# Early-row schedule that uses below-diagonal blocks for both layers at once, with whole-block loads, merged input loads and a later bias load

A Trainium2 kernel in raw Bass, reviewed for correctness before it was run.

## The reference

~~~python
import numpy as np
import jax
import jax.numpy as jnp
def _softmax(x, axis=-1):
    return jax.nn.softmax(x, axis=axis)
def _gelu(x):
    return jax.nn.gelu(x, approximate=True)
def _silu(x):
    return jax.nn.silu(x)
def _sigmoid(x):
    return jax.nn.sigmoid(x)
def _layernorm(x, axis=-1, eps=1e-05):
    m = jnp.mean(x, axis=axis, keepdims=True)
    v = jnp.var(x, axis=axis, keepdims=True)
    return (x - m) / jnp.sqrt(v + eps)
def _scatter_add(tgt, idx, src, axis=0):
    return tgt.at[idx].add(src)
def _segment_sum(src, seg, n):
    return jax.ops.segment_sum(src, seg, n)
kernel_name = 'mk_adj_preln_d2_adj_r2_2010b6'
def setup_inputs(seed: int=0):
    np.random.seed(seed)
    _w = jnp.asarray
    def _rec_inputs():
        import jax
        import jax.numpy as jnp
        _gk = jax.random.key(seed)
        x = -0.000929 + 1 * jax.random.normal(jax.random.fold_in(_gk, 1), (8192, 64), jnp.float32)
        _a = jax.random.bernoulli(jax.random.fold_in(_gk, 2), 0.000244141, (8192, 8192))
        _a = jnp.logical_or(_a, jnp.swapaxes(_a, -1, -2))
        _a = jnp.logical_or(_a, jnp.eye(8192, dtype=bool))
        _af = _a.astype(jnp.float32)
        _af = _af * jax.random.uniform(jax.random.fold_in(_gk, 3), (8192, 8192), jnp.float32, 0.05, 1)
        adj = _af
        return (x, adj)
    x, adj = _rec_inputs()
    def _L0_gnn_setup():
        import jax, jax.numpy as jnp
        import numpy as np
        P_DROP = 0.1
        key = jax.random.key(seed)
        k1, k2, k3 = jax.random.split(key, 3)
        N, D = (8192, 64)
        x = jax.random.normal(k1, (N, D), dtype=jnp.float32)
        adj = jax.random.uniform(k2, (N, N), dtype=jnp.float32)
        u = jax.random.uniform(k3, (N, D), dtype=jnp.float32)
        return {'x': x, 'adj': adj, 'u': u}
    _L0_gnn_all = _L0_gnn_setup()
    _L0_gnn_in = {k: v for k, v in _L0_gnn_all.items() if k in ('u',)}
    del _L0_gnn_all
    def _L1_gnn_setup():
        import jax, jax.numpy as jnp
        import numpy as np
        N = 8192
        F_IN = 64
        F_OUT = 64
        key = jax.random.key(seed)
        k1, k2, k3 = jax.random.split(key, 3)
        inp = jax.random.normal(k1, (N, F_IN), dtype=jnp.float32)
        adj = jax.random.uniform(k2, (N, N), dtype=jnp.float32)
        limit = np.sqrt(6.0 / (F_IN + F_OUT)).astype(np.float32)
        W = jax.random.uniform(k3, (F_IN, F_OUT), dtype=jnp.float32, minval=-limit, maxval=limit)
        b = jnp.zeros((F_OUT,), dtype=jnp.float32)
        return {'input': inp, 'adj': adj, 'W': W, 'b': b}
    _L1_gnn_all = _L1_gnn_setup()
    _L1_gnn_in = {k: v for k, v in _L1_gnn_all.items() if k in ('W', 'b')}
    del _L1_gnn_all
    return {'x': x, 'adj': adj, 'L0_gnn_u': _L0_gnn_in['u'], 'L1_gnn_W': _L1_gnn_in['W'], 'L1_gnn_b': _L1_gnn_in['b']}
def reference(x, adj, L0_gnn_u, L1_gnn_W, L1_gnn_b):
    import jax
    import jax.numpy as jnp
    def _L0_gnn_ref(x, adj, u):
        import jax, jax.numpy as jnp
        import numpy as np
        P_DROP = 0.1
        keep = (u >= P_DROP).astype(x.dtype)
        x_drop = x * keep / (1.0 - P_DROP)
        return jnp.matmul(adj, x_drop)
    def _L1_gnn_ref(input, adj, W, b):
        import jax, jax.numpy as jnp
        import numpy as np
        N = 8192
        F_IN = 64
        F_OUT = 64
        h = input @ W
        out = adj @ h + b
        return out
    h = jnp.maximum(_layernorm(x, axis=-1), 0.0)
    x = x + _L0_gnn_ref(h, adj, L0_gnn_u)
    h = jnp.maximum(_layernorm(x, axis=-1), 0.0)
    x = x + _L1_gnn_ref(h, adj, L1_gnn_W, L1_gnn_b)
    return x
_drawn_inputs = setup_inputs
def setup_inputs(seed=0):
    import zlib
    import numpy as np
    out = dict(_drawn_inputs(seed))
    spreads = {'L1_gnn_b': (0.0, 0.1)}
    factors = {}
    for name, (base, spread) in spreads.items():
        noise = np.random.default_rng([zlib.crc32(name.encode()), seed]).standard_normal(out[name].shape)
        drawn = base * np.exp(spread * noise) if base else spread * noise
        out[name] = jnp.asarray(drawn.astype(out[name].dtype))
    for name, factor in factors.items():
        out[name] = (out[name] * factor).astype(out[name].dtype)
    return out
~~~

## The kernel before

This version passed the check below.

~~~python
import concourse.bass as bass
from concourse import mybir
from contextlib import ExitStack
P = 128
N = 8192
D = 64
BLK = 512
BLOCKS = N // BLK
TILES = BLK // P
PARTS = 2
PART_TILES = TILES // PARTS
PAIRS = BLOCKS // 2
KEPT = 3
SLOTS = 33
SUM_BANKS = 4
STEP, BLOCK_LOAD, ROW_LEAD = 0.858, 2.545, 10.0
GROUPS = [(0, 1), (1, 2)] + [(k, k + 2) for k in range(2, BLOCKS, 2)]
GROUP_OF = {k: g for g, (k0, k1) in enumerate(GROUPS) for k in range(k0, k1)}
DROP = 0.1
EPS = 1e-05
class Item:
    def __init__(self, kind, blocks, k, row=None):
        self.kind, self.blocks, self.k, self.row = kind, blocks, k, row
        self.steps = 2 if kind == "one" else 4
        self.sum = None
class Sum:
    def __init__(self, p, half, n):
        self.p, self.half, self.first = p, half, n
def stays(i, k):
    return k <= i // 2 * 2 + 1 + KEPT
def merged(queues, lead):
    total = sum(t.steps * STEP for q in queues for t in q)
    done, now, out = [0] * len(queues), 0.0, []
    while any(d < len(q) for d, q in zip(done, queues)):
        best = None
        for n, q in enumerate(queues):
            if done[n] == len(q):
                continue
            at = (done[n] + 0.5) / len(q)
            if n == len(queues) - 1:
                if now < lead and any(d < len(r) for d, r in zip(done[:-1], queues)):
                    continue
                at = (lead + (total - lead) * at) / total
            if best is None or at < best[0]:
                best = (at, n)
        t = queues[best[1]][done[best[1]]]
        done[best[1]] += 1
        out.append(t)
        now += t.steps * STEP
    return out
def order_of_items():
    items, waiting = [], []
    for s in range(BLOCKS + 1):
        ones, both, late = [], [], []
        k = s - 1
        if s < BLOCKS:
            far = [j for j in range(s, BLOCKS) if not stays(s, j)]
            near = [j for j in range(s, BLOCKS) if stays(s, j)]
            ones = [Item("one", [(s, j)], j, s) for j in (near + far if s == 0 else far + near[::-1])]
            both = [Item("both", [(s, j)], j, s) for j in range(s - 1)]
        if s:
            if k % 2 == 0:
                other = ones.pop(0)
                late.append(Item("mix", [(k, k), other.blocks[0]], k, s))
            for p in range(PAIRS - 1, -1, -1):
                if 2 * p + 1 <= k:
                    t = Item("pair", [(2 * p, k), (2 * p + 1, k)], k)
                    if stays(2 * p, k):
                        late.append(t)
                    else:
                        waiting.append((s + (s < BLOCKS), t))
        again = [t for at, t in waiting if at <= s]
        if s < BLOCKS:
            spare = 2 * STEP * (BLOCKS + s) + 4 * STEP * len(late)
            again = again[:max(0, int((0.97 * spare - BLOCKS * BLOCK_LOAD) / (2 * BLOCK_LOAD - 4 * STEP * 0.97)))]
        waiting = [w for w in waiting if w[1] not in again]
        if s == BLOCKS:
            items += [t for t in again if t.k < k] + late + [t for t in again if t.k == k]
        else:
            if s:
                late.append(Item("both", [(s, k)], k, s))
            items += merged([both, ones, again, late], ROW_LEAD)
    assert not waiting
    return items
def plan():
    items = order_of_items()
    uses = {}
    for n, t in enumerate(items):
        t.n = n
        for b in t.blocks:
            uses.setdefault(b, []).append(n)
    loads, held = [], {}
    for n, t in enumerate(items):
        t.loads = []
        for b in t.blocks:
            if b in held:
                t.loads.append(held.pop(b))
                continue
            after = [m for m in uses[b] if m > n]
            keep = t.kind != "pair" and after and stays(*b)
            parts = [{"block": b, "part": part, "item": n, "until": after[0] if keep else n} for part in range(PARTS)]
            if keep:
                held[b] = parts
            t.loads.append(parts)
        fresh = [parts for parts in t.loads if parts[0]["item"] == n]
        loads += [parts[part] for part in range(PARTS) for parts in fresh]
    free, holder, count = [-1.0] * SLOTS, [None] * SLOTS, [0] * SLOTS
    for load in loads:
        slot = min(range(SLOTS), key=lambda q: free[q])
        assert free[slot] < load["item"], "a block needs a slot that is still held"
        count[slot] += 1
        load["slot"], load["before"], load["arrived"] = slot, holder[slot], 16 * count[slot]
        holder[slot], free[slot] = load, load["until"] + load["part"] / PARTS
    row_items = {s: [[], []] for s in range(BLOCKS)}
    for n, t in enumerate(items):
        if t.row is not None:
            for half in range(2):
                if t.kind == "one" or (t.kind == "both" and half != t.row % 2) or (t.kind == "mix" and half == 1):
                    row_items[t.row][half].append(n)
    row_first = {s: [h[0] for h in halves] for s, halves in row_items.items()}
    row_last = {s: [h[-1] for h in halves] for s, halves in row_items.items()}
    sums, row_sum = [], {}
    for n, t in enumerate(items):
        if t.kind == "pair":
            t.sum = Sum(t.blocks[0][0] // 2, None, n)
            sums.append(t.sum)
        elif t.kind == "mix":
            t.sum = Sum(t.k // 2, 0, n)
            sums.append(t.sum)
        elif t.kind == "both":
            if t.row not in row_sum:
                row_sum[t.row] = Sum(t.row // 2, t.row % 2, n)
                sums.append(row_sum[t.row])
            t.sum = row_sum[t.row]
        if t.sum is not None:
            t.sum.last = n
    for index, q in enumerate(sorted(sums, key=lambda q: q.last)):
        q.index = index
    bank_free, bank_of = [-1] * SUM_BANKS, [None] * SUM_BANKS
    for q in sums:
        q.bank = min(range(SUM_BANKS), key=lambda b: bank_free[b])
        assert bank_free[q.bank] < q.first, "more open sums than banks"
        q.before = bank_of[q.bank]
        bank_free[q.bank], bank_of[q.bank] = q.last, q
    row_end = {max(last): s for s, last in row_last.items()}
    pair_end = {}
    for q in sums:
        pair_end[q.p] = max(pair_end.get(q.p, -1), q.last)
    finals = sorted(range(PAIRS), key=lambda p: pair_end[p])
    return items, loads, sums, row_first, row_last, row_end, pair_end, finals
def bass_gnn(nc, x, adj, u, w, b, out):
    f32 = mybir.dt.float32
    ALU, ACT, AX = mybir.AluOpType, mybir.ActivationFunctionType, mybir.AxisListType
    items, loads, sums, row_first, row_last, row_end, pair_end, finals = plan()
    closing = {q.last: q for q in sums}
    final_of = {p: n for n, p in enumerate(finals)}
    final_end = {pair_end[p]: p for p in finals}
    END = len(items)
    with ExitStack() as ctx:
        def sb(name, shape, dt=f32):
            return ctx.enter_context(nc.sbuf_tensor(name, shape, dt))
        def sem(name):
            return ctx.enter_context(nc.semaphore(name))
        blocks = sb("blocks", [P, SLOTS, PART_TILES * BLK])
        features = sb("features", [P, N // P, 2 * D])
        rows = sb("rows", [P, N // P, D])
        acc = sb("acc", [P, PAIRS, BLK])
        sums_sb = sb("sums_sb", [P, 2, BLK])
        fold = sb("fold", [P, D])
        pair_w = sb("pair_w", [P, 2 * D])
        bias = sb("bias", [P, D])
        eps = sb("eps", [P, 1])
        total = sb("total", [P, N // P])
        square = sb("square", [P, N // P])
        dev = sb("dev", [P, N // P])
        total2 = sb("total2", [P, TILES])
        square2 = sb("square2", [P, TILES])
        dev2 = sb("dev2", [P, TILES])
        centred2 = sb("centred2", [P, TILES, D])
        squares2 = sb("squares2", [P, TILES, D])
        u_sb = acc[:, :, :].rearrange("p a (t d) -> p (a t) d", d=D)
        centred = features[:, :, D:2 * D]
        x_squares = features[:, :, 0:D]
        row_sums = ctx.enter_context(nc.psum_tensor("row_sums", [P, 2, BLK], f32))
        turned = ctx.enter_context(nc.psum_tensor("turned", [P, 2, BLK], f32))
        banks = ctx.enter_context(nc.psum_tensor("banks", [P, SUM_BANKS, BLK], f32))
        block_arrived = [sem(f"block_arrived{n}") for n in range(SLOTS)]
        x_arrived = [sem(f"x_arrived{n}") for n in range(len(GROUPS))]
        u_arrived = [sem(f"u_arrived{n}") for n in range(len(GROUPS))]
        weights_arrived = sem("weights_arrived")
        cleared = sem("cleared")
        constants = sem("constants")
        warm = sem("warm")
        x_step = sem("x_step")
        x_centred = sem("x_centred")
        x_squared = sem("x_squared")
        x_summed = sem("x_summed")
        x_dev = sem("x_dev")
        x_scale = sem("x_scale")
        keep_ready = sem("keep_ready")
        keep_scaled = sem("keep_scaled")
        xd_ready = sem("xd_ready")
        acc_cleared = sem("acc_cleared")
        part_used = sem("part_used")
        row_copied = sem("row_copied")
        turned_ready = sem("turned_ready")
        turned_taken = sem("turned_taken")
        sum_added = sem("sum_added")
        h2_step = sem("h2_step")
        h2_summed = sem("h2_summed")
        h2_dev = sem("h2_dev")
        h2_ready = sem("h2_ready")
        biased = sem("biased")
        rows_ready = sem("rows_ready")
        stored = sem("stored")
        block = ctx.enter_context(nc.Block())
        def tiles_of(k):
            return slice(k * TILES, (k + 1) * TILES)
        def group_tiles(g):
            return slice(GROUPS[g][0] * TILES, GROUPS[g][1] * TILES)
        @block.sync
        def _(sp):
            for g in range(len(GROUPS)):
                t = group_tiles(g)
                sp.dma_start(rows[:, t, :], x[:, t, :]).then_inc(x_arrived[g], 16)
                sp.dma_start(u_sb[:, t, :], u[:, t, :]).then_inc(u_arrived[g], 16)
            for load in loads:
                before = load["before"]
                if before is not None:
                    sp.wait_ge(part_used, PARTS * before["until"] + before["part"] + 1)
                i, k = load["block"]
                sp.dma_start(blocks[:, load["slot"], :], adj[(i * BLOCKS + k) * PARTS + load["part"], :, :])\
                    .then_inc(block_arrived[load["slot"]], 16)
            for n, p in enumerate(finals):
                t = slice(2 * p * TILES, (2 * p + 2) * TILES)
                sp.wait_ge(rows_ready, n + 1)
                sp.wait_ge(turned_taken, BLOCKS + n + 1)
                sp.dma_start(out[:, t, :], rows[:, t, :]).then_inc(stored, 16)
            sp.wait_ge(stored, 16 * PAIRS)
        @block.gpsimd
        def _(pool):
            nc.gpsimd.memset(eps[:, :], EPS).then_inc(cleared, 1)
            nc.gpsimd.memset(fold[:, :], 0.0).then_inc(cleared, 1)
            nc.gpsimd.memset(pair_w[:, :], 0.0).then_inc(cleared, 1)
            pool.wait_ge(cleared, 3)
            nc.gpsimd.affine_select(out=fold[:, :], in_=fold[:, :], compare_op=ALU.not_equal, fill=1.0,
                                    base=0, pattern=[[-1, D]], channel_multiplier=1).then_inc(cleared, 1)
            pool.wait_ge(cleared, 4)
            nc.gpsimd.affine_select(out=fold[:, :], in_=fold[:, :], compare_op=ALU.not_equal, fill=1.0,
                                    base=-D, pattern=[[-1, D]], channel_multiplier=1).then_inc(constants, 1)
            pool.dma_start(pair_w[0:D, 0:D], w).then_inc(weights_arrived, 16)
            pool.dma_start(pair_w[D:P, D:2 * D], w).then_inc(weights_arrived, 16)
            pool.dma_start(bias[:, :], b.rearrange("(a n) -> a n", a=1).to_broadcast([P, D]))\
                .then_inc(weights_arrived, 16)
            for g, (k0, k1) in enumerate(GROUPS):
                t = group_tiles(g)
                pool.wait_ge(u_arrived[g], 16)
                nc.gpsimd.tensor_scalar(u_sb[:, t, :], u_sb[:, t, :], DROP, 1.0 / (1.0 - DROP),
                                        ALU.is_ge, ALU.mult).then_inc(keep_ready, 1)
                pool.wait_ge(keep_ready, g + 1)
                pool.wait_ge(x_scale, g + 1)
                shape = [P, (k1 - k0) * TILES, D]
                nc.gpsimd.tensor_tensor(u_sb[:, t, :], u_sb[:, t, :], square[:, t].unsqueeze(2).to_broadcast(shape),
                                        ALU.mult).then_inc(keep_scaled, 1)
            pool.wait_ge(xd_ready, len(GROUPS))
            nc.gpsimd.memset(acc[:, :, :], 0.0).then_inc(acc_cleared, 1)
        @block.scalar
        def _(act):
            def square_x(g):
                t = group_tiles(g)
                act.wait_ge(x_centred, g + 1)
                nc.scalar.activation(x_squares[:, t, :], centred[:, t, :], ACT.Square).then_inc(x_squared, 1)
            def deviation_x(g):
                t = group_tiles(g)
                act.wait_ge(x_summed, g + 1)
                nc.scalar.activation(dev[:, t], square[:, t], ACT.Sqrt, bias=eps[:, 0:1], scale=1.0 / D)\
                    .then_inc(x_dev, 1)
            act.wait_ge(cleared, 1)
            nc.scalar.activation(dev[:, 0:1], eps[:, 0:1], ACT.Sqrt).then_inc(warm, 1)
            act.wait_ge(warm, 1)
            for g in range(len(GROUPS)):
                square_x(g)
                deviation_x(g)
            for s in range(BLOCKS):
                act.wait_ge(part_used, PARTS * (max(row_last[s]) + 1))
                if s >= 2:
                    act.wait_ge(turned_ready, s - 1)
                nc.scalar.activation(sums_sb[:, s % 2, :], row_sums[:, s % 2, :], ACT.Copy).then_inc(row_copied, 1)
                act.wait_ge(h2_summed, s + 1)
                nc.scalar.activation(dev2[:, :], square2[:, :], ACT.Sqrt, bias=eps[:, 0:1], scale=1.0 / D)\
                    .then_inc(h2_dev, 1)
        @block.vector
        def _(dve):
            steps = [0]
            def link(instruction):
                steps[0] += 1
                instruction.then_inc(x_step, 1)
                dve.wait_ge(x_step, steps[0])
            def centre_x(g):
                t = group_tiles(g)
                shape = [P, t.stop - t.start, D]
                dve.wait_ge(x_arrived[g], 16)
                link(nc.vector.tensor_reduce(total[:, t], rows[:, t, :], AX.X, ALU.add))
                link(nc.vector.tensor_scalar(total[:, t], total[:, t], -1.0 / D, None, ALU.mult))
                nc.vector.tensor_tensor(centred[:, t, :], rows[:, t, :], total[:, t].unsqueeze(2).to_broadcast(shape),
                                        ALU.add).then_inc(x_centred, 1)
            def sum_squares_x(g):
                t = group_tiles(g)
                dve.wait_ge(x_squared, g + 1)
                nc.vector.tensor_reduce(square[:, t], x_squares[:, t, :], AX.X, ALU.add).then_inc(x_summed, 1)
            def scale_x(g):
                t = group_tiles(g)
                dve.wait_ge(x_dev, g + 1)
                nc.vector.reciprocal(square[:, t], dev[:, t]).then_inc(x_scale, 1)
            def drop_x(g):
                t = group_tiles(g)
                dve.wait_ge(keep_scaled, g + 1)
                nc.vector.scalar_tensor_tensor(out=features[:, t, 0:D], in0=centred[:, t, :], scalar=0.0,
                                               in1=u_sb[:, t, :], op0=ALU.max, op1=ALU.mult).then_inc(xd_ready, 1)
            h2_steps = [0]
            def link2(instruction):
                h2_steps[0] += 1
                instruction.then_inc(h2_step, 1)
                dve.wait_ge(h2_step, h2_steps[0])
            def row_of_layer_1(s):
                shape = [P, TILES, D]
                mine = rows[:, tiles_of(s), :]
                bank = turned[:, s % 2, 0:TILES * D].rearrange("p (t d) -> p t d", d=D)
                dve.wait_ge(turned_ready, s + 1)
                nc.vector.tensor_tensor(mine, mine, bank, ALU.add).then_inc(turned_taken, 1)
                dve.wait_ge(turned_taken, s + 1)
                link2(nc.vector.tensor_reduce(total2[:, :], mine, AX.X, ALU.add))
                link2(nc.vector.tensor_scalar(total2[:, :], total2[:, :], -1.0 / D, None, ALU.mult))
                link2(nc.vector.tensor_tensor(centred2[:, :, :], mine, total2[:, :].unsqueeze(2).to_broadcast(shape),
                                              ALU.add))
                link2(nc.vector.tensor_tensor(squares2[:, :, :], centred2[:, :, :], centred2[:, :, :], ALU.mult))
                nc.vector.tensor_reduce(square2[:, :], squares2[:, :, :], AX.X, ALU.add).then_inc(h2_summed, 1)
                if s == 0:
                    dve.wait_ge(weights_arrived, 48)
                nc.vector.tensor_tensor(mine, mine, bias[:, :].unsqueeze(1).to_broadcast(shape), ALU.add)\
                    .then_inc(biased, 1)
                dve.wait_ge(h2_dev, s + 1)
                link2(nc.vector.reciprocal(square2[:, :], dev2[:, :]))
                nc.vector.scalar_tensor_tensor(
                    out=features[:, tiles_of(s), D:2 * D], in0=centred2[:, :, :], scalar=0.0,
                    in1=square2[:, :].unsqueeze(2).to_broadcast(shape), op0=ALU.max, op1=ALU.mult)\
                    .then_inc(h2_ready, 1)
            def add_sum(q):
                at = slice(0, P) if q.half is None else slice(q.half * D, (q.half + 1) * D)
                dve.wait_ge(part_used, PARTS * (q.last + 1))
                if q.index == 0:
                    dve.wait_ge(acc_cleared, 1)
                else:
                    dve.wait_ge(sum_added, q.index)
                nc.vector.tensor_tensor(acc[at, q.p, :], acc[at, q.p, :], banks[at, q.bank, :], ALU.add)\
                    .then_inc(sum_added, 1)
            def pair_of_rows(p):
                n = final_of[p]
                mine = rows[:, 2 * p * TILES:(2 * p + 2) * TILES, :].rearrange("p (r t) d -> p r t d", r=2)
                bank = turned[:, n % 2, :].rearrange("p (t r d) -> p r t d", t=TILES, r=2)
                dve.wait_ge(turned_ready, BLOCKS + n + 1)
                if n == 0:
                    dve.wait_ge(biased, BLOCKS)
                nc.vector.tensor_tensor(mine[:, 0, :, :], mine[:, 0, :, :], bank[:, 0, :, :], ALU.add)\
                    .then_inc(rows_ready, 1)
                nc.vector.tensor_tensor(mine[:, 1, :, :], mine[:, 1, :, :], bank[:, 1, :, :], ALU.add)\
                    .then_inc(turned_taken, 1)
            for g in range(len(GROUPS) + 1):
                if g < len(GROUPS):
                    centre_x(g)
                if g:
                    scale_x(g - 1)
                if g < len(GROUPS):
                    sum_squares_x(g)
                if g:
                    drop_x(g - 1)
            for n in range(END + 2):
                if n in closing:
                    add_sum(closing[n])
                if n - 1 in row_end:
                    row_of_layer_1(row_end[n - 1])
                if n - 1 in final_end:
                    pair_of_rows(final_end[n - 1])
        @block.tensor
        def _(pe):
            def arrived(t, part):
                for parts in t.loads:
                    if parts[part]["item"] == t.n:
                        pe.wait_ge(block_arrived[parts[part]["slot"]], parts[part]["arrived"])
            def tile_of(parts, j):
                at = j % PART_TILES * BLK
                return blocks[:, parts[j // PART_TILES]["slot"], at:at + BLK]
            def layer_1(t, parts, j, half, first, last):
                s, k = t.row, parts[0]["block"][1]
                at = slice(half * D, (half + 1) * D)
                return nc.tensor.matmul(row_sums[at, s % 2, :], features[:, k * TILES + j, 0:D], tile_of(parts, j),
                                        start=first and t.n == row_first[s][half],
                                        stop=last and t.n == row_last[s][half])
            def layer_2(t, parts, j, half):
                at = slice(half * D, (half + 1) * D)
                return nc.tensor.matmul(banks[at, t.sum.bank, :], features[:, t.k * TILES + j, D:2 * D],
                                        tile_of(parts, j),
                                        start=t.n == t.sum.first and j == 0,
                                        stop=t.n == t.sum.last and j == TILES - 1)
            def multiply(t):
                s = t.row
                if s is not None and t.n == min(row_first[s]) and s >= 2:
                    pe.wait_ge(row_copied, s - 1)
                if s == 0:
                    pe.wait_ge(xd_ready, GROUP_OF[t.k] + 1)
                if t.sum is not None:
                    pe.wait_ge(h2_ready, t.k + 1)
                    if t.n == t.sum.first and t.sum.before is not None:
                        pe.wait_ge(sum_added, t.sum.before.index + 1)
                for part in range(PARTS):
                    arrived(t, part)
                    for j in range(part * PART_TILES, (part + 1) * PART_TILES):
                        if t.kind == "one":
                            done = layer_1(t, t.loads[0], j, j % 2, j < 2, j >= TILES - 2)
                        elif t.kind == "both":
                            layer_1(t, t.loads[0], j, 1 - s % 2, j == 0, j == TILES - 1)
                            done = layer_2(t, t.loads[0], j, s % 2)
                        elif t.kind == "pair":
                            layer_2(t, t.loads[0], j, 0)
                            done = layer_2(t, t.loads[1], j, 1)
                        else:
                            layer_2(t, t.loads[0], j, 0)
                            done = layer_1(t, t.loads[1], j, 1, j == 0, j == TILES - 1)
                    done.then_inc(part_used, 1)
            def turn_row(s):
                if s == 0:
                    pe.wait_ge(constants, 1)
                if s >= 2:
                    pe.wait_ge(turned_taken, s - 1)
                pe.wait_ge(row_copied, s + 1)
                for j in range(TILES):
                    for half in range(2):
                        at, nodes = slice(half * D, (half + 1) * D), j * P + half * D
                        done = nc.tensor.matmul(turned[at, s % 2, j * D:(j + 1) * D],
                                                sums_sb[:, s % 2, nodes:nodes + D], fold[:, :], start=True, stop=True)
                done.then_inc(turned_ready, 1)
            def turn_pair(p):
                n = final_of[p]
                if n == 0:
                    pe.wait_ge(weights_arrived, 48)
                pe.wait_ge(turned_taken, BLOCKS + n - 1)
                pe.wait_ge(sum_added, closing[pair_end[p]].index + 1)
                for j in range(TILES):
                    for half in range(2):
                        at, nodes = slice(half * D, (half + 1) * D), j * P + half * D
                        done = nc.tensor.matmul(turned[at, n % 2, j * P:(j + 1) * P],
                                                acc[:, p, nodes:nodes + D], pair_w[:, :], start=True, stop=True)
                done.then_inc(turned_ready, 1)
            for n in range(END + 2):
                if n < END:
                    multiply(items[n])
                if n - 1 in row_end:
                    turn_row(row_end[n - 1])
                if n - 1 in final_end:
                    turn_pair(final_end[n - 1])
def kernel(x, adj, L0_gnn_u, L1_gnn_W, L1_gnn_b):
    import numpy as np
    import concourse.bacc as bacc
    from concourse.bass_utils import run_bass_kernel_spmd
    def by_partition(a):
        return np.ascontiguousarray(np.asarray(a).reshape(N // P, P, D).transpose(1, 0, 2))
    blocks = np.ascontiguousarray(
        np.asarray(adj).reshape(BLOCKS, BLK, BLOCKS, PARTS, PART_TILES, P).transpose(0, 2, 3, 5, 4, 1)
    ).reshape(BLOCKS * BLOCKS * PARTS, P, PART_TILES * BLK)
    arrays = {"x": by_partition(x), "adj": blocks, "u": by_partition(L0_gnn_u),
              "w": np.ascontiguousarray(L1_gnn_W), "b": np.ascontiguousarray(L1_gnn_b)}
    nc = bacc.Bacc("TRN2", target_bir_lowering=False, num_devices=1)
    args = [nc.dram_tensor(f"in_{name}", a.shape, mybir.dt.from_np(a.dtype), kind="ExternalInput").ap()
            for name, a in arrays.items()]
    out = nc.dram_tensor("out", (P, N // P, D), mybir.dt.float32, kind="ExternalOutput").ap()
    bass_gnn(nc, *args, out)
    r = run_bass_kernel_spmd(nc, [{f"in_{name}": a for name, a in arrays.items()}], core_ids=[0])
    return np.ascontiguousarray(r.results[0]["out"].transpose(1, 0, 2)).reshape(N, D)
~~~

## The change

The change keeps the array and the transfers better balanced in the first rows. Once the layer-2 features of block columns 0 to 2 exist, blocks of rows up to 9 are fetched early and each is used once for both layers; the early layer-1 share is kept in `ahead` and joined to the row's sum when that row closes. Blocks are now loaded whole into 15 slots, x and u arrive in two large transfers each, and the bias is loaded late and added to rows 0 to 8 in one instruction.

~~~diff
--- before.py
+++ after.py
@@ -6,17 +6,21 @@
 D = 64
 BLK = 512
 BLOCKS = N // BLK
 TILES = BLK // P
-PARTS = 2
+PARTS = 1
 PART_TILES = TILES // PARTS
 PAIRS = BLOCKS // 2
-KEPT = 3
-SLOTS = 33
+KEPT = 2
+SLOTS = 15
+AHEAD_ROWS, AHEAD_TO = 3, 10
 SUM_BANKS = 4
-STEP, BLOCK_LOAD, ROW_LEAD = 0.858, 2.545, 10.0
+STEP, BLOCK_LOAD, LANDING, H2_LEAD, ROW_LEAD = 0.858, 2.49, 1.6, 6.0, 10.0
 GROUPS = [(0, 1), (1, 2)] + [(k, k + 2) for k in range(2, BLOCKS, 2)]
+HALF = N // P // 2
+HALF_OF = [k0 * TILES // HALF for k0, _ in GROUPS]
 GROUP_OF = {k: g for g, (k0, k1) in enumerate(GROUPS) for k in range(k0, k1)}
+BIAS_ROW = 8
 DROP = 0.1
 EPS = 1e-05
 class Item:
     def __init__(self, kind, blocks, k, row=None):
@@ -24,9 +28,9 @@
         self.steps = 2 if kind == "one" else 4
         self.sum = None
 class Sum:
     def __init__(self, p, half, n):
-        self.p, self.half, self.first = p, half, n
+        self.p, self.half, self.first, self.ahead = p, half, n, None
 def stays(i, k):
     return k <= i // 2 * 2 + 1 + KEPT
 def merged(queues, lead):
     total = sum(t.steps * STEP for q in queues for t in q)
@@ -47,40 +51,88 @@
         done[best[1]] += 1
         out.append(t)
         now += t.steps * STEP
     return out
+def layer_2_of(k, ones, waiting):
+    late = []
+    if k % 2 == 0:
+        other = ones.pop(0)
+        late.append(Item("mix", [(k, k), other.blocks[0]], k, k + 1))
+    for p in range(PAIRS - 1, -1, -1):
+        if 2 * p + 1 <= k:
+            t = Item("pair", [(2 * p, k), (2 * p + 1, k)], k)
+            if stays(2 * p, k):
+                late.append(t)
+            else:
+                waiting.append((min(k + 2, BLOCKS), t))
+    if k + 1 < BLOCKS:
+        late.append(Item("both", [(k + 1, k)], k, k + 1))
+    return late
+def layer_1_of(s):
+    far = [j for j in range(s, BLOCKS) if not stays(s, j)]
+    near = [j for j in range(s, BLOCKS) if stays(s, j)]
+    return [Item("one", [(s, j)], j, s) for j in (near + far if s == 0 else far + near[::-1])]
+def first_rows(waiting):
+    items, kept, taken, ready = [], [], set(), []
+    more, here = [], set()
+    array = transfer = 0.0
+    def put(t):
+        nonlocal array, transfer
+        for b in t.blocks:
+            if b in here:
+                here.discard(b)
+            else:
+                transfer += BLOCK_LOAD
+                array = max(array, transfer + LANDING)
+                if t.kind != "pair" and b[1] >= b[0] and stays(*b):
+                    here.add(b)
+        array += t.steps * STEP
+        items.append(t)
+    for s in range(AHEAD_ROWS + 1):
+        ones = layer_1_of(s)
+        own = [Item("both", [(s, j)], j, s) for j in range(s - 1) if (s, j) not in taken]
+        if s:
+            for t in layer_2_of(s - 1, ones, waiting):
+                (kept if all(b in here for b in t.blocks) else more).append(t)
+            more += [Item("ahead", [(i, s - 1)], s - 1, i) for i in range(s + 1, AHEAD_TO)]
+        own += ones
+        while own or any(t.row == s for t in kept + more):
+            kept_now = [t for t in kept if ready[t.k] <= array]
+            more_now = [t for t in more if ready[t.k] <= array]
+            if kept_now and (array < transfer + BLOCK_LOAD + LANDING or not (own or more_now)):
+                t = kept_now[0]
+            elif more_now:
+                t = more_now[0]
+            elif own:
+                t = own[0]
+            else:
+                array = min(ready[t.k] for t in kept + more)
+                continue
+            for queue in (kept, more, own):
+                if t in queue:
+                    queue.remove(t)
+            if t.kind == "ahead":
+                taken.add(t.blocks[0])
+            put(t)
+        ready.append(array + H2_LEAD)
+    return items, kept + [t for t in more if t.kind != "ahead"], taken
 def order_of_items():
-    items, waiting = [], []
-    for s in range(BLOCKS + 1):
-        ones, both, late = [], [], []
-        k = s - 1
-        if s < BLOCKS:
-            far = [j for j in range(s, BLOCKS) if not stays(s, j)]
-            near = [j for j in range(s, BLOCKS) if stays(s, j)]
-            ones = [Item("one", [(s, j)], j, s) for j in (near + far if s == 0 else far + near[::-1])]
-            both = [Item("both", [(s, j)], j, s) for j in range(s - 1)]
-        if s:
-            if k % 2 == 0:
-                other = ones.pop(0)
-                late.append(Item("mix", [(k, k), other.blocks[0]], k, s))
-            for p in range(PAIRS - 1, -1, -1):
-                if 2 * p + 1 <= k:
-                    t = Item("pair", [(2 * p, k), (2 * p + 1, k)], k)
-                    if stays(2 * p, k):
-                        late.append(t)
-                    else:
-                        waiting.append((s + (s < BLOCKS), t))
+    waiting = []
+    items, left, taken = first_rows(waiting)
+    for s in range(AHEAD_ROWS + 1, BLOCKS + 1):
+        ones = layer_1_of(s)
+        both = left + [Item("both", [(s, j)], j, s) for j in range(s - 1) if s < BLOCKS and (s, j) not in taken]
+        left = []
+        late = layer_2_of(s - 1, ones, waiting)
         again = [t for at, t in waiting if at <= s]
-        if s < BLOCKS:
-            spare = 2 * STEP * (BLOCKS + s) + 4 * STEP * len(late)
-            again = again[:max(0, int((0.97 * spare - BLOCKS * BLOCK_LOAD) / (2 * BLOCK_LOAD - 4 * STEP * 0.97)))]
+        if s == BLOCKS:
+            items += [t for t in again if t.k < s - 1] + late + [t for t in again if t.k == s - 1]
+        else:
+            work = STEP * sum(t.steps for t in ones + both + late)
+            loads = BLOCK_LOAD * (len(ones) + len(both) + 1)
+            again = again[:max(0, int((0.97 * work - loads) / (2 * BLOCK_LOAD - 4 * STEP * 0.97)))]
+            items += merged([both, ones, again, late], ROW_LEAD)
         waiting = [w for w in waiting if w[1] not in again]
-        if s == BLOCKS:
-            items += [t for t in again if t.k < k] + late + [t for t in again if t.k == k]
-        else:
-            if s:
-                late.append(Item("both", [(s, k)], k, s))
-            items += merged([both, ones, again, late], ROW_LEAD)
     assert not waiting
     return items
 def plan():
     items = order_of_items()
@@ -126,17 +178,26 @@
             sums.append(t.sum)
         elif t.kind == "mix":
             t.sum = Sum(t.k // 2, 0, n)
             sums.append(t.sum)
+        elif t.kind == "ahead":
+            t.sum = Sum(t.row // 2, t.row % 2, n)
+            t.sum.ahead = t.row
+            sums.append(t.sum)
         elif t.kind == "both":
             if t.row not in row_sum:
                 row_sum[t.row] = Sum(t.row // 2, t.row % 2, n)
                 sums.append(row_sum[t.row])
             t.sum = row_sum[t.row]
         if t.sum is not None:
             t.sum.last = n
-    for index, q in enumerate(sorted(sums, key=lambda q: q.last)):
-        q.index = index
+    done, ahead_done = 0, {}
+    for q in sorted(sums, key=lambda q: q.last):
+        q.earlier = done
+        done += 1 if q.ahead is None else 2
+        q.done = done
+        if q.ahead is not None:
+            ahead_done[q.ahead] = done
     bank_free, bank_of = [-1] * SUM_BANKS, [None] * SUM_BANKS
     for q in sums:
         q.bank = min(range(SUM_BANKS), key=lambda b: bank_free[b])
         assert bank_free[q.bank] < q.first, "more open sums than banks"
@@ -146,16 +207,18 @@
     pair_end = {}
     for q in sums:
         pair_end[q.p] = max(pair_end.get(q.p, -1), q.last)
     finals = sorted(range(PAIRS), key=lambda p: pair_end[p])
-    return items, loads, sums, row_first, row_last, row_end, pair_end, finals
+    return items, loads, sums, ahead_done, row_first, row_last, row_end, pair_end, finals
 def bass_gnn(nc, x, adj, u, w, b, out):
     f32 = mybir.dt.float32
     ALU, ACT, AX = mybir.AluOpType, mybir.ActivationFunctionType, mybir.AxisListType
-    items, loads, sums, row_first, row_last, row_end, pair_end, finals = plan()
+    items, loads, sums, ahead_done, row_first, row_last, row_end, pair_end, finals = plan()
     closing = {q.last: q for q in sums}
     final_of = {p: n for n, p in enumerate(finals)}
     final_end = {pair_end[p]: p for p in finals}
+    first_ahead = min(ahead_done) // 2
+    joined_by = {s: n + 1 for n, s in enumerate(sorted(ahead_done))}
     END = len(items)
     with ExitStack() as ctx:
         def sb(name, shape, dt=f32):
             return ctx.enter_context(nc.sbuf_tensor(name, shape, dt))
@@ -164,8 +227,9 @@
         blocks = sb("blocks", [P, SLOTS, PART_TILES * BLK])
         features = sb("features", [P, N // P, 2 * D])
         rows = sb("rows", [P, N // P, D])
         acc = sb("acc", [P, PAIRS, BLK])
+        ahead = sb("ahead", [P, max(ahead_done) // 2 - first_ahead + 1, BLK])
         sums_sb = sb("sums_sb", [P, 2, BLK])
         fold = sb("fold", [P, D])
         pair_w = sb("pair_w", [P, 2 * D])
         bias = sb("bias", [P, D])
@@ -184,11 +248,12 @@
         row_sums = ctx.enter_context(nc.psum_tensor("row_sums", [P, 2, BLK], f32))
         turned = ctx.enter_context(nc.psum_tensor("turned", [P, 2, BLK], f32))
         banks = ctx.enter_context(nc.psum_tensor("banks", [P, SUM_BANKS, BLK], f32))
         block_arrived = [sem(f"block_arrived{n}") for n in range(SLOTS)]
-        x_arrived = [sem(f"x_arrived{n}") for n in range(len(GROUPS))]
-        u_arrived = [sem(f"u_arrived{n}") for n in range(len(GROUPS))]
+        x_arrived = [sem(f"x_arrived{n}") for n in range(2)]
+        u_arrived = [sem(f"u_arrived{n}") for n in range(2)]
         weights_arrived = sem("weights_arrived")
+        bias_arrived = sem("bias_arrived")
         cleared = sem("cleared")
         constants = sem("constants")
         warm = sem("warm")
         x_step = sem("x_step")
@@ -202,8 +267,9 @@
         xd_ready = sem("xd_ready")
         acc_cleared = sem("acc_cleared")
         part_used = sem("part_used")
         row_copied = sem("row_copied")
+        row_joined = sem("row_joined")
         turned_ready = sem("turned_ready")
         turned_taken = sem("turned_taken")
         sum_added = sem("sum_added")
         h2_step = sem("h2_step")
@@ -219,12 +285,12 @@
         def group_tiles(g):
             return slice(GROUPS[g][0] * TILES, GROUPS[g][1] * TILES)
         @block.sync
         def _(sp):
-            for g in range(len(GROUPS)):
-                t = group_tiles(g)
-                sp.dma_start(rows[:, t, :], x[:, t, :]).then_inc(x_arrived[g], 16)
-                sp.dma_start(u_sb[:, t, :], u[:, t, :]).then_inc(u_arrived[g], 16)
+            for n in range(2):
+                t = slice(n * HALF, (n + 1) * HALF)
+                sp.dma_start(rows[:, t, :], x[:, t, :]).then_inc(x_arrived[n], 16)
+                sp.dma_start(u_sb[:, t, :], u[:, t, :]).then_inc(u_arrived[n], 16)
             for load in loads:
                 before = load["before"]
                 if before is not None:
                     sp.wait_ge(part_used, PARTS * before["until"] + before["part"] + 1)
@@ -249,13 +315,11 @@
             nc.gpsimd.affine_select(out=fold[:, :], in_=fold[:, :], compare_op=ALU.not_equal, fill=1.0,
                                     base=-D, pattern=[[-1, D]], channel_multiplier=1).then_inc(constants, 1)
             pool.dma_start(pair_w[0:D, 0:D], w).then_inc(weights_arrived, 16)
             pool.dma_start(pair_w[D:P, D:2 * D], w).then_inc(weights_arrived, 16)
-            pool.dma_start(bias[:, :], b.rearrange("(a n) -> a n", a=1).to_broadcast([P, D]))\
-                .then_inc(weights_arrived, 16)
             for g, (k0, k1) in enumerate(GROUPS):
                 t = group_tiles(g)
-                pool.wait_ge(u_arrived[g], 16)
+                pool.wait_ge(u_arrived[HALF_OF[g]], 16)
                 nc.gpsimd.tensor_scalar(u_sb[:, t, :], u_sb[:, t, :], DROP, 1.0 / (1.0 - DROP),
                                         ALU.is_ge, ALU.mult).then_inc(keep_ready, 1)
                 pool.wait_ge(keep_ready, g + 1)
                 pool.wait_ge(x_scale, g + 1)
@@ -263,8 +327,12 @@
                 nc.gpsimd.tensor_tensor(u_sb[:, t, :], u_sb[:, t, :], square[:, t].unsqueeze(2).to_broadcast(shape),
                                         ALU.mult).then_inc(keep_scaled, 1)
             pool.wait_ge(xd_ready, len(GROUPS))
             nc.gpsimd.memset(acc[:, :, :], 0.0).then_inc(acc_cleared, 1)
+            nc.gpsimd.memset(ahead[:, :, :], 0.0).then_inc(acc_cleared, 1)
+            pool.wait_ge(part_used, PARTS * (max(row_last[BIAS_ROW - 1]) + 1))
+            pool.dma_start(bias[:, :], b.rearrange("(a n) -> a n", a=1).to_broadcast([P, D]))\
+                .then_inc(bias_arrived, 16)
         @block.scalar
         def _(act):
             def square_x(g):
                 t = group_tiles(g)
@@ -284,9 +352,10 @@
             for s in range(BLOCKS):
                 act.wait_ge(part_used, PARTS * (max(row_last[s]) + 1))
                 if s >= 2:
                     act.wait_ge(turned_ready, s - 1)
-                nc.scalar.activation(sums_sb[:, s % 2, :], row_sums[:, s % 2, :], ACT.Copy).then_inc(row_copied, 1)
+                at = slice(s % 2 * D, s % 2 * D + D) if s in ahead_done else slice(0, P)
+                nc.scalar.activation(sums_sb[at, s % 2, :], row_sums[at, s % 2, :], ACT.Copy).then_inc(row_copied, 1)
                 act.wait_ge(h2_summed, s + 1)
                 nc.scalar.activation(dev2[:, :], square2[:, :], ACT.Sqrt, bias=eps[:, 0:1], scale=1.0 / D)\
                     .then_inc(h2_dev, 1)
         @block.vector
@@ -298,9 +367,9 @@
                 dve.wait_ge(x_step, steps[0])
             def centre_x(g):
                 t = group_tiles(g)
                 shape = [P, t.stop - t.start, D]
-                dve.wait_ge(x_arrived[g], 16)
+                dve.wait_ge(x_arrived[HALF_OF[g]], 16)
                 link(nc.vector.tensor_reduce(total[:, t], rows[:, t, :], AX.X, ALU.add))
                 link(nc.vector.tensor_scalar(total[:, t], total[:, t], -1.0 / D, None, ALU.mult))
                 nc.vector.tensor_tensor(centred[:, t, :], rows[:, t, :], total[:, t].unsqueeze(2).to_broadcast(shape),
                                         ALU.add).then_inc(x_centred, 1)
@@ -334,12 +403,14 @@
                 link2(nc.vector.tensor_tensor(centred2[:, :, :], mine, total2[:, :].unsqueeze(2).to_broadcast(shape),
                                               ALU.add))
                 link2(nc.vector.tensor_tensor(squares2[:, :, :], centred2[:, :, :], centred2[:, :, :], ALU.mult))
                 nc.vector.tensor_reduce(square2[:, :], squares2[:, :, :], AX.X, ALU.add).then_inc(h2_summed, 1)
-                if s == 0:
-                    dve.wait_ge(weights_arrived, 48)
-                nc.vector.tensor_tensor(mine, mine, bias[:, :].unsqueeze(1).to_broadcast(shape), ALU.add)\
-                    .then_inc(biased, 1)
+                if s == BIAS_ROW:
+                    dve.wait_ge(bias_arrived, 16)
+                if s >= BIAS_ROW:
+                    since = rows[:, slice(0 if s == BIAS_ROW else s * TILES, (s + 1) * TILES), :]
+                    nc.vector.tensor_tensor(since, since, bias[:, :].unsqueeze(1).to_broadcast(
+                        [P, since.shape[1], D]), ALU.add).then_inc(biased, 1)
                 dve.wait_ge(h2_dev, s + 1)
                 link2(nc.vector.reciprocal(square2[:, :], dev2[:, :]))
                 nc.vector.scalar_tensor_tensor(
                     out=features[:, tiles_of(s), D:2 * D], in0=centred2[:, :, :], scalar=0.0,
@@ -347,21 +418,33 @@
                     .then_inc(h2_ready, 1)
             def add_sum(q):
                 at = slice(0, P) if q.half is None else slice(q.half * D, (q.half + 1) * D)
                 dve.wait_ge(part_used, PARTS * (q.last + 1))
-                if q.index == 0:
-                    dve.wait_ge(acc_cleared, 1)
+                if q.earlier == 0:
+                    dve.wait_ge(acc_cleared, 2)
                 else:
-                    dve.wait_ge(sum_added, q.index)
+                    dve.wait_ge(sum_added, q.earlier)
                 nc.vector.tensor_tensor(acc[at, q.p, :], acc[at, q.p, :], banks[at, q.bank, :], ALU.add)\
                     .then_inc(sum_added, 1)
+                if q.ahead is not None:
+                    at = slice((1 - q.half) * D, (2 - q.half) * D)
+                    mine = ahead[at, q.p - first_ahead, :]
+                    nc.vector.tensor_tensor(mine, mine, banks[at, q.bank, :], ALU.add).then_inc(sum_added, 1)
+            def join_ahead(s):
+                at = slice((1 - s % 2) * D, (2 - s % 2) * D)
+                dve.wait_ge(part_used, PARTS * (max(row_last[s]) + 1))
+                dve.wait_ge(sum_added, ahead_done[s])
+                if s >= 2:
+                    dve.wait_ge(turned_ready, s - 1)
+                nc.vector.tensor_tensor(sums_sb[at, s % 2, :], row_sums[at, s % 2, :],
+                                        ahead[at, s // 2 - first_ahead, :], ALU.add).then_inc(row_joined, 1)
             def pair_of_rows(p):
                 n = final_of[p]
                 mine = rows[:, 2 * p * TILES:(2 * p + 2) * TILES, :].rearrange("p (r t) d -> p r t d", r=2)
                 bank = turned[:, n % 2, :].rearrange("p (t r d) -> p r t d", t=TILES, r=2)
                 dve.wait_ge(turned_ready, BLOCKS + n + 1)
                 if n == 0:
-                    dve.wait_ge(biased, BLOCKS)
+                    dve.wait_ge(biased, BLOCKS - BIAS_ROW)
                 nc.vector.tensor_tensor(mine[:, 0, :, :], mine[:, 0, :, :], bank[:, 0, :, :], ALU.add)\
                     .then_inc(rows_ready, 1)
                 nc.vector.tensor_tensor(mine[:, 1, :, :], mine[:, 1, :, :], bank[:, 1, :, :], ALU.add)\
                     .then_inc(turned_taken, 1)
@@ -376,8 +459,10 @@
                     drop_x(g - 1)
             for n in range(END + 2):
                 if n in closing:
                     add_sum(closing[n])
+                if n in row_end and row_end[n] in ahead_done:
+                    join_ahead(row_end[n])
                 if n - 1 in row_end:
                     row_of_layer_1(row_end[n - 1])
                 if n - 1 in final_end:
                     pair_of_rows(final_end[n - 1])
@@ -395,31 +480,40 @@
                 at = slice(half * D, (half + 1) * D)
                 return nc.tensor.matmul(row_sums[at, s % 2, :], features[:, k * TILES + j, 0:D], tile_of(parts, j),
                                         start=first and t.n == row_first[s][half],
                                         stop=last and t.n == row_last[s][half])
+            def layer_1_ahead(t, parts, j, half):
+                at = slice(half * D, (half + 1) * D)
+                return nc.tensor.matmul(banks[at, t.sum.bank, :], features[:, t.k * TILES + j, 0:D],
+                                        tile_of(parts, j), start=j == 0, stop=j == TILES - 1)
             def layer_2(t, parts, j, half):
                 at = slice(half * D, (half + 1) * D)
                 return nc.tensor.matmul(banks[at, t.sum.bank, :], features[:, t.k * TILES + j, D:2 * D],
                                         tile_of(parts, j),
                                         start=t.n == t.sum.first and j == 0,
                                         stop=t.n == t.sum.last and j == TILES - 1)
             def multiply(t):
                 s = t.row
-                if s is not None and t.n == min(row_first[s]) and s >= 2:
+                if s is not None and s >= 2 and t.n == min(row_first[s]):
                     pe.wait_ge(row_copied, s - 1)
+                    if s - 2 in ahead_done:
+                        pe.wait_ge(row_joined, joined_by[s - 2])
                 if s == 0:
                     pe.wait_ge(xd_ready, GROUP_OF[t.k] + 1)
                 if t.sum is not None:
                     pe.wait_ge(h2_ready, t.k + 1)
                     if t.n == t.sum.first and t.sum.before is not None:
-                        pe.wait_ge(sum_added, t.sum.before.index + 1)
+                        pe.wait_ge(sum_added, t.sum.before.done)
                 for part in range(PARTS):
                     arrived(t, part)
                     for j in range(part * PART_TILES, (part + 1) * PART_TILES):
                         if t.kind == "one":
                             done = layer_1(t, t.loads[0], j, j % 2, j < 2, j >= TILES - 2)
                         elif t.kind == "both":
                             layer_1(t, t.loads[0], j, 1 - s % 2, j == 0, j == TILES - 1)
+                            done = layer_2(t, t.loads[0], j, s % 2)
+                        elif t.kind == "ahead":
+                            layer_1_ahead(t, t.loads[0], j, 1 - s % 2)
                             done = layer_2(t, t.loads[0], j, s % 2)
                         elif t.kind == "pair":
                             layer_2(t, t.loads[0], j, 0)
                             done = layer_2(t, t.loads[1], j, 1)
@@ -432,8 +526,10 @@
                     pe.wait_ge(constants, 1)
                 if s >= 2:
                     pe.wait_ge(turned_taken, s - 1)
                 pe.wait_ge(row_copied, s + 1)
+                if s in ahead_done:
+                    pe.wait_ge(row_joined, joined_by[s])
                 for j in range(TILES):
                     for half in range(2):
                         at, nodes = slice(half * D, (half + 1) * D), j * P + half * D
                         done = nc.tensor.matmul(turned[at, s % 2, j * D:(j + 1) * D],
@@ -441,11 +537,11 @@
                 done.then_inc(turned_ready, 1)
             def turn_pair(p):
                 n = final_of[p]
                 if n == 0:
-                    pe.wait_ge(weights_arrived, 48)
+                    pe.wait_ge(weights_arrived, 32)
                 pe.wait_ge(turned_taken, BLOCKS + n - 1)
-                pe.wait_ge(sum_added, closing[pair_end[p]].index + 1)
+                pe.wait_ge(sum_added, closing[pair_end[p]].done)
                 for j in range(TILES):
                     for half in range(2):
                         at, nodes = slice(half * D, (half + 1) * D), j * P + half * D
                         done = nc.tensor.matmul(turned[at, n % 2, j * P:(j + 1) * P],
~~~

## The check

The check is the build for the chip, then a run in the instruction-level simulator with its race detector on. The run must end, and the outputs must be finite and agree with the reference within bounds. The ways it can end:

A. it passes
B. a data race: two accesses to the same memory (SBUF, PSUM or DRAM) that nothing orders, a PSUM bank conflict among them
C. a semaphore race: a wait that different increments can meet, or an increment or clear that is not ordered with a wait and can change what the wait sees
D. deadlock or hang: instructions wait on each other for ever, whether the build finds the cycle, the simulator stops, or the run times out
E. NaN or inf turns up in an output or on the way
F. wrong values: finite, but they differ from the reference by more than the check allows
G. a read of memory that was never written or still holds another tile's data, or an access out of bounds
H. the build refuses the kernel: no space, an operand or instruction that the hardware rules do not allow, or a check of the builder such as low-precision accumulation
I. the chip stops the program with an error

## The review, before the run

**Coverage.** `first_rows` takes (2..9, 0), (3..9, 1) and (4..9, 2) as `ahead` items, 21 in all. Later `both` lists drop them through `(s, j) not in taken`, so no block is counted twice.

An `ahead` item still untaken when `first_rows` comes to its own row would be counted twice. That cannot happen: `more_now` goes before `own`, and each row has at least 12 `one` items of 1.716 or more against `H2_LEAD` 6.0. In row 1 the model gives three `one` items (16–18), the mix (19), both(1,0) (20), then ahead (2..9, 0) at 21–28.

**Deadlock.** The PE runs `multiply(items[n])` before `turn_row(row_end[n - 1])`, so the item right after a row end must not need that row's h2.
- In the first rows the `ready` test forces `one` items or older pairs there.
- From row 4 on, `both` and `again` have k ≤ s-2, and `late` waits for `ROW_LEAD`.
- At the tail, the k=14 pairs come before anything with k=15.
- A load waits only for an item earlier than its own.

**Sum banks and `sum_added`.** An ahead sum adds 2, any other sum adds 1 (129 in total). The DVE runs sums in order of `q.last` and waits `q.earlier`. The PE reuses a bank only after `t.sum.before.done`, which includes both DVE reads. Example: item 25 reuses item 21's bank and waits for 4 = 1+1+2. At most two sums are open against four banks.

**`ahead`.** It is cleared by Pool, and the first sum waits `acc_cleared` 2. Each update follows the previous one through `q.earlier`, and the join waits `ahead_done[s]`. It is indexed by pairs 1..4, and halves agree: layer 1 in `1 - s % 2`, layer 2 in `s % 2`.

**`sums_sb` and `row_sums`.** ACT writes half `s % 2` and the DVE the other half, both after `turned_ready` ≥ s-1. `turn_row` waits `row_copied` and `row_joined`. The PE overwrites the bank for row s only after `row_copied` s-1 and `joined_by[s - 2]`. `row_joined` counts rows 2..9 in order as 1..8.

**PSUM flags.** The two groups of an ahead item share a bank but write partitions 0–63 and 64–127. The Trainium skill's "PSUM — Partial Sum Buffer" says start clears only the quadrants written, so neither erases the other.

**Least trusted place.** ACT and DVE may read the same `row_sums` bank at the same moment, because both are released by the same `part_used` count. Both accesses are reads, on disjoint quadrant pairs. The same skill page reports different quadrants of one bank as clean. Only a checker that works on whole banks and counts reads would object.

**Bias.** Pool issues it after row 7's last item; nothing up to then needs it. Row 8 waits `bias_arrived` 16 and adds it to rows 0..8, after those rows' statistics were read through linked steps. Increments of `biased` are 8 (rows 8..15), against the wait `BLOCKS - BIAS_ROW` = 8. `weights_arrived` now has two DMAs and the wait is 32.

**Input loads.** `HALF` is 32 tiles. Groups start at k0 = 0,1,2,4,…,14 and none crosses k=8. u shares memory with `acc`, which is cleared only after `xd_ready` 9.

**Slots.** `KEPT` 2 holds at most 8 blocks from earlier rows plus 4 of the current one. A fresh pair makes 14, under 15, so the assertion holds. Each slot's next load waits `before["until"] + 1`, and arrivals count 16 per load on a semaphore per slot.

**Space.** Blocks 120, features 32, rows 16, acc 16, ahead 8, sums 4 and about 4 KiB of small tensors give about 200 KiB per partition. The earlier version used about 204, and the skill's SBUF page gives about 208 usable. PSUM still takes 8 banks.

**Numerics and reads.** All is fp32; only the order of sums changes. Every half of `row_sums`, `banks` and `sums_sb` is written before it is read.

Chances: A 80, B 9, C 2, D 3, E 0.5, F 2.5, G 1, H 1.5, I 0.5.

Forecast: A

## The result

The version passed the check. It also gave the right result on a Trainium2 chip.

## Which parts matter

Each of these was run through the same check:

- the change without its part at lines 267 to 341 (from `@block.scalar`) of the kernel before: was refused by the build ("IndexError: list index out of range /   line 565, in kernel: bass_gnn(nc, *args, out) /   line 356, in bass_gnn: @block.vector")

## Why

The version passes because every value it now splits between two writers or two counts has its other half updated to match.

**A row's sum has two evacuators.** For rows 2 to 9, ACT copies half `s % 2` of `row_sums` into `sums_sb`, and the DVE joins the other half with `ahead`. Both start after `part_used` reaches the row's last item. The reader is `turn_row`, which waits `pe.wait_ge(row_copied, s + 1)` and `pe.wait_ge(row_joined, joined_by[s])`. Joins run in row order, so `joined_by` gives 1 to 8 for rows 2 to 9.

The wait in `turn_row` is the load-bearing one. `turn_row(s - 2)` comes in PE program order before item `min(row_first[s])`, because rows are planned in order and `row_first` ignores the `ahead` items, which may come earlier. The `row_joined` wait in `multiply` therefore repeats an order already imposed. Without the one in `turn_row`, the PE could read half of `sums_sb` before the DVE writes it (not run).

**Both engines read one bank.** ACT and the DVE may read the same `row_sums` bank together, on partitions 0–63 and 64–127. They share no quadrant. The check accepted this and the chip result was right. No run shows whether the two reads overlapped in time.

**Sums that count two.** An ahead sum raises `sum_added` twice. `q.earlier` and `q.done` replace the old `index`, and the bank reuse wait became `t.sum.before.done`. With pairs 64, mixes 8, row sums 15 and 21 ahead items, the total is 64 + 8 + 15 + 42 = 129. Had the bank wait stayed at `index + 1`, the PE could overwrite a bank before the DVE took its ahead half (not run).

**No wait on a later row.** `multiply(items[n])` runs before `turn_row(row_end[n - 1])`. `first_rows` appends `array + H2_LEAD` when a row ends, so no item using that row's h2 is ready for the very next place, and `own` is not empty. An item with that k there would stop the PE in `multiply` on `h2_ready`. The DVE could raise that count only after the `turn_row` that comes next on the PE (not run).

**Counts that shrank together.** The bias left `weights_arrived`, so two DMAs give 32 and `turn_pair` waits 32. `biased` rises for rows 8 to 15, eight times, against `BLOCKS - BIAS_ROW` = 8. The bias add of row 8 covers rows 0 to 8 after their statistics were read. A wait left at 48 or 16 could never be met (not run).

**Inputs in halves.** `x_arrived` and `u_arrived` now have two entries, indexed by `HALF_OF[g]`. No group crosses tile 32.

**The run with a part left out.** Lines 267 to 341 hold three edits: ACT's half copy, the `HALF_OF` index in `centre_x`, and the bias timing. The old `x_arrived[g]` meets a list of two while g runs to 8, which fits "IndexError: list index out of range" in `@block.vector`. The build stopped there, so this run says nothing about the half copy or the bias. With the half copy alone undone, ACT and the DVE would write the same half of `sums_sb`; with the bias timing alone undone, the old wait of 48 would never be met (both not run).

No single wait was tested alone, and no time was measured.

## On a chip

The simulator pass alone leaves open whether ACT and the DVE, reading different quadrants of one `row_sums` bank at the same moment, get clean data on silicon. The PSUM skill page measures different quadrants of one bank as clean, and the chip result shown was right. Nothing shown says how many chip runs were made or whether the two reads met in time.

## The review in hindsight

The forecast was right. The step that decided it was following both halves of a row's sum to their reader: "`turn_row` waits `row_copied` and `row_joined`", together with the double count in `sum_added`, worked out for item 25 as 4 = 1+1+2. Its least trusted place, two engines reading one bank on disjoint quadrants, was judged by the quadrant rule and held in the check.

One point it leaves out: its statement that the bank is overwritten only after `joined_by[s - 2]` is true, but the wait in `multiply` is not what first imposes that order. The same wait in `turn_row(s - 2)` has already been passed by the PE in program order, so that line adds no order.

"At most two sums are open against four banks" was stated without its count. It does follow: a row's `both` sum is open from that row's first `both` item to its last, rows do not overlap, and mix, pair and ahead sums each open and close within one item. The build's assertion does not check the two, but it would refuse more open sums than the four banks.

## What to carry to other kernels

When a change splits one buffer's evacuation between two engines, find the reader and check that it waits for both counts; then look for the same order imposed earlier in program order before calling any wait essential. When one event starts to raise a semaphore twice, or a DMA leaves a shared semaphore, recount every wait on it. When a list of semaphores gets shorter, check every index into it on every engine: here one old index was enough for the build to refuse the kernel.
